# A change to a kernel

A Trainium2 kernel in Tile for eight cores. Each change is traced through the code before it is run; then its result is given, and at the end why.

## The inputs

From the reference program:

~~~python
kernel_name = 'mk_cond_resid_d2_seqx_r4_e79b26'
~~~

The reference program's inputs, by name, type and shape, before any split over the cores:

~~~text
x: bfloat16 [2, 1024, 256]
cond_1024: bfloat16 [2, 256]
L0_cond_W_in: bfloat16 [256, 256]
L0_cond_b_in: bfloat16 [256]
L0_cond_Wih0: bfloat16 [768, 256]
L0_cond_Whh0: bfloat16 [768, 256]
L0_cond_bih0: bfloat16 [768]
L0_cond_bhh0: bfloat16 [768]
L0_cond_Wih1: bfloat16 [768, 256]
L0_cond_Whh1: bfloat16 [768, 256]
L0_cond_bih1: bfloat16 [768]
L0_cond_bhh1: bfloat16 [768]
L0_cond_W_out: bfloat16 [256, 256]
L0_cond_b_out: bfloat16 [256]
L0_cond_W_gate: bfloat16 [256, 256]
L0_cond_b_gate: bfloat16 [256]
L1_cond_router_W: bfloat16 [512, 8]
L1_cond_router_bias: bfloat16 [8]
L1_cond_w1: bfloat16 [256, 512]
L1_cond_w3: bfloat16 [256, 512]
L1_cond_w2: bfloat16 [512, 256]
L1_cond_W1e: bfloat16 [8, 256, 256]
L1_cond_W2e: bfloat16 [8, 256, 256]
~~~

## The kernel

This version passes the check below.

~~~python
import contextlib
import ml_dtypes
import numpy as np
import concourse.bass as bass
import concourse.tile as tile
from concourse import mybir
from concourse.masks import make_identity
BF = mybir.dt.bfloat16
F32 = mybir.dt.float32
ACT = mybir.ActivationFunctionType
ALU = mybir.AluOpType
AX = mybir.AxisListType
W = 32
OWN = 256
N = W + OWN
NB = 4
CB = N // NB
K1 = 5
K2 = 5
TOL = 2.0 ** -6
def input_shard_spec():
    return {}
def kernel(tc, ins, outs):
    nc = tc.nc
    pid = nc.partition_id()
    x = ins["x"].rearrange("b t c -> (b t) c")
    cond = ins["cond_1024"]
    out = outs[0].rearrange("b t c -> (b t) c")
    p0 = lambda k: ins["L0_cond_" + k]
    p1 = lambda k: ins["L1_cond_" + k]
    mask = np.zeros((8, 128), np.float32)
    mask[0::4] = 30000.0
    maskt = nc.inline_tensor(mask.astype(ml_dtypes.bfloat16), name="first_mask")
    sb = np.zeros((17, 2, 6, CB), np.float32)
    for i in range(2):
        sb[i, :, i] = sb[6 + i, :, i] = 1.0
        sb[2 + i, :, 2 + i] = sb[8 + i, :, 2 + i] = 1.0
        sb[4 + i, :, 4 + i] = 1.0
        sb[12, 0, 2 + i, :W] = 1.0
    selbt = nc.inline_tensor(sb.astype(ml_dtypes.bfloat16), name="bias_rows")
    sm_ = np.zeros((17, 2, N), np.float32)
    for i in range(2):
        sm_[13 + i, i] = sm_[15 + i, i] = 1.0
    selmt = nc.inline_tensor(sm_.astype(ml_dtypes.bfloat16), name="mix_rows")
    with contextlib.ExitStack() as st:
        cp = st.enter_context(tc.tile_pool(name="const", bufs=1))
        wk = st.enter_context(tc.tile_pool(name="work", bufs=2))
        gp = st.enter_context(tc.tile_pool(name="psum", bufs=1, space=bass.MemoryType.PSUM))
        def bank(name, shape, dt=F32, tag="m", bufs=2):
            return gp.tile(shape, dt, name=name, tag=tag, bufs=bufs)
        warm = cp.tile([128, 512], BF, name="warm")
        nc.vector.memset(warm[:], 0.0)
        ident = cp.tile([128, 128], BF, name="ident")
        nc.vector.memset(ident[:], 0.0)
        make_identity(nc, ident[:], nomemset=True)
        nc.scalar.preload_act_table(ACT.Sigmoid)
        def raw(name, n_o):
            return cp.tile([128, n_o, 256], BF, name=name)
        def load(eng, t, ap):
            eng.dma_start(out=t, in_=ap.rearrange("(o p) c -> p o c", p=128))
        win_r, wo_r, wg_r = raw("win_r", 2), raw("wo_r", 2), raw("wg_r", 2)
        wih_r = [[raw("wih0a", 3), raw("wih0b", 3)], [raw("wih1a", 3), raw("wih1b", 3)]]
        whh_r = [[raw("whh0a", 3), raw("whh0b", 3)], [raw("whh1a", 3), raw("whh1b", 3)]]
        x_tok = raw("x_tok", 2)
        x_hal = cp.tile([W, 256], BF, name="x_hal")
        vec = [cp.tile([17, 128], BF, name=f"vec{l}") for l in range(2)]
        selb = cp.tile([17, 2, 6, CB], BF, name="selb")
        selm = cp.tile([17, 2, N], BF, name="selm")
        ctxb = cp.tile([128, 256], BF, name="ctxb")
        rb = cp.tile([128, 8], BF, name="rb")
        rw = cp.tile([128, 4, 8], BF, name="rw")
        w1 = cp.tile([128, 2, 512], BF, name="w1")
        w3 = cp.tile([128, 2, 512], BF, name="w3")
        w2 = cp.tile([128, 4, 256], BF, name="w2")
        w1e = cp.tile([128, 16, 256], BF, name="w1e")
        w2e = cp.tile([128, 16, 256], BF, name="w2e")
        def vload(eng, dst, ap):
            eng.dma_start(out=dst, in_=ap.rearrange("(r c) -> r c", c=128))
        bat = pid // 4
        load(nc.scalar, win_r[:], p0("W_in"))
        load(nc.scalar, wih_r[0][0][:], p0("Wih0")[0:384, :])
        nc.sync.dma_start(out=x_tok[:], in_=x[bass.ds(pid * OWN, OWN), :].rearrange("(o p) c -> p o c", p=128))
        hoff = ((pid + 7) % 8) * OWN + (OWN - W)
        nc.sync.dma_start(out=x_hal[:], in_=x[bass.ds(hoff, W), :])
        nc.scalar.dma_start(out=selm[:], in_=selmt[:, :, :])
        vload(nc.gpsimd, vec[0][13:15, :], p0("b_in"))
        vload(nc.gpsimd, vec[0][0:6, :], p0("bih0"))
        vload(nc.gpsimd, vec[0][6:12, :], p0("bhh0"))
        nc.sync.dma_start(out=vec[0][15:17, :], in_=cond[bass.ds(bat, 1), :].rearrange("a (r c) -> (a r) c", c=128))
        nc.sync.dma_start(out=vec[0][12:13, :], in_=maskt[bass.ds(pid, 1), :])
        load(nc.sync, wih_r[0][1][:], p0("Wih0")[384:768, :])
        nc.scalar.dma_start(out=selb[:], in_=selbt[:, :, :, :])
        load(nc.sync, whh_r[0][0][:], p0("Whh0")[0:384, :])
        load(nc.sync, whh_r[0][1][:], p0("Whh0")[384:768, :])
        vload(nc.gpsimd, vec[1][0:6, :], p0("bih1"))
        vload(nc.gpsimd, vec[1][6:12, :], p0("bhh1"))
        vload(nc.gpsimd, vec[1][13:15, :], p0("b_gate"))
        vload(nc.gpsimd, vec[1][15:17, :], p0("b_out"))
        nc.sync.dma_start(out=vec[1][12:13, :], in_=maskt[bass.ds(pid, 1), :])
        for i in range(2):
            load(nc.sync, wih_r[1][i][:], p0("Wih1")[i * 384:(i + 1) * 384, :])
            load(nc.sync, whh_r[1][i][:], p0("Whh1")[i * 384:(i + 1) * 384, :])
        nc.sync.dma_start(out=ctxb[:], in_=cond[bass.ds(bat, 1), :].broadcast_to([128, 256]))
        load(nc.sync, wg_r[:], p0("W_gate"))
        load(nc.sync, wo_r[:], p0("W_out"))
        nc.gpsimd.dma_start(out=rb[:], in_=p1("router_bias").rearrange("(a c) -> a c", a=1).broadcast_to([128, 8]))
        nc.gpsimd.dma_start(out=rw[:], in_=p1("router_W").rearrange("(k p) e -> p k e", p=128))
        load(nc.sync, w1[:], p1("w1"))
        load(nc.sync, w3[:], p1("w3"))
        load(nc.sync, w2[:], p1("w2"))
        nc.sync.dma_start(out=w1e[:], in_=p1("W1e").rearrange("e (k p) c -> p (e k) c", p=128))
        nc.sync.dma_start(out=w2e[:], in_=p1("W2e").rearrange("e (k p) c -> p (e k) c", p=128))
        for i in range(8):
            pw = bank("pw", [128, 512])
            nc.tensor.matmul(pw[:], lhsT=warm[:, 0:128], rhs=warm[:], start=True, stop=True)
        cpy = {"act": nc.scalar.copy, "dve": nc.vector.tensor_copy}
        def transpose_w(name, parts, engs, tags=("m", "m")):
            m = parts[0].shape[1]
            t = cp.tile([128, 2, len(parts) * m * 128], BF, name=name)
            for i, r in enumerate(parts):
                pt = bank("pt", [128, 2, m, 128], BF, tag=tags[i], bufs=2 if tags[i] == "m" else 1)
                for k in range(2):
                    for q in range(m):
                        nc.tensor.transpose(pt[:, k, q, :], r[:, q, k * 128:(k + 1) * 128], ident[:])
                cpy[engs[i]](out=t[:, :, i * m * 128:(i + 1) * m * 128], in_=pt[:].rearrange("p k q c -> p k (q c)"))
            return t
        winT = transpose_w("winT", [win_r], ("act",))
        xT = cp.tile([128, 2, N], BF, name="xT")
        for k in range(2):
            pt = bank("ptx", [128, N], BF, tag=f"pa{k}", bufs=1)
            for a in range(2):
                nc.tensor.transpose(pt[:, W + a * 128:W + (a + 1) * 128], x_tok[:, a, k * 128:(k + 1) * 128], ident[:])
            nc.tensor.transpose(pt[:, 0:W], x_hal[:, k * 128:(k + 1) * 128], ident[0:W, 0:W])
            cpy[("dve", "act")[k]](out=xT[:, k, :], in_=pt[:])
        mix = cp.tile([128, 2, N], BF, name="mix")
        for o in range(2):
            pm = bank("pm", [128, N], tag=f"pb{o}", bufs=1)
            for k in range(2):
                nc.tensor.matmul(pm[:], lhsT=winT[:, k, o * 128:(o + 1) * 128], rhs=xT[:, k, :], start=(k == 0), stop=False)
            nc.tensor.matmul(pm[:], lhsT=vec[0][:], rhs=selm[:, o, :], start=False, stop=True)
            nc.scalar.activation(out=mix[:, o, :], in_=pm[:], func=ACT.Tanh)
        XG = [cp.tile([128, 8, N], BF, name=f"xg{l}") for l in range(2)]
        wihT = [transpose_w("wih0T", wih_r[0], ("dve", "act")), None]
        whhT = [None, None]
        cols = cp.tile([128, 2, 17], F32, name="cols")
        def columns(l):
            pv = bank("pv", [128, 18], BF)
            nc.tensor.transpose(pv[:, 0:17], vec[l][:], ident[0:17, 0:17])
            nc.scalar.copy(out=cols[:, l], in_=pv[:, 0:17])
            for o in range(2):
                nc.vector.tensor_scalar(out=XG[l][:, 2 + o, :], in0=warm[:, 0:N], scalar1=cols[:, l, 10 + o:11 + o], scalar2=None, op0=ALU.add)
        HB = [[cp.tile([128, 2, CB + 2], BF, name=f"hb{l}{j}") for j in range(NB)] for l in range(2)]
        ZB = [cp.tile([128, 2, CB + 2], BF, name=f"zb{j}") for j in range(NB)]
        BB = [cp.tile([128, 2, CB + 2], BF, name=f"bb{j}") for j in range(NB)]
        for j in range(NB):
            nc.gpsimd.memset(ZB[j][:, :, 0:2], 0.0)
            nc.gpsimd.memset(BB[j][:, :, 0:2], 0.0)
        blk = lambda j: slice(j * CB, (j + 1) * CB)
        flat = lambda t: t[:].rearrange("p c t -> p (c t)")
        HL = [[cp.tile([128, 2, CB + 2], BF, name=f"hl{l}{j}") for j in range(NB)] for l in range(2)]
        diff = [cp.tile([128, NB, 2, CB], BF, name=f"diff{l}") for l in range(2)]
        chk = cp.tile([128, 10], F32, name="chk")
        steps = [(l, it, j) for l, K in ((0, K1), (1, K2)) for it in range(K) for j in range(NB)]
        live = {}
        def put(s):
            if s >= len(steps):
                return
            l, it, j = steps[s]
            pa = bank(f"pa{j}", [128, 4, CB], tag=f"pa{s % 3}", bufs=1)
            pb = bank(f"pb{j}", [128, 4, CB], tag=f"pb{s % 3}", bufs=1)
            if it == 0:
                v = 0 if j == 0 else 1
                nc.tensor.matmul(pa[:, 0:2], lhsT=vec[l][:], rhs=selb[:, v, 0:2], start=True, stop=False, skip_group_check=True)
                nc.tensor.matmul(pb[:], lhsT=vec[l][:], rhs=selb[:, v, 2:6], start=True, stop=False, skip_group_check=True)
            else:
                nc.tensor.matmul(pa[:], lhsT=ident[:], rhs=XG[l][:, 0:4, blk(j)], start=True, stop=False, skip_group_check=True)
                nc.tensor.matmul(pb[:], lhsT=ident[:], rhs=XG[l][:, 4:8, blk(j)], start=True, stop=False, skip_group_check=True)
            live[s] = dict(pa=pa, pb=pb)
        def project(s):
            l, it, j = steps[s]
            pa, pb = live[s]["pa"], live[s]["pb"]
            for o in (0, 1, 4, 5, 2, 3) if it else range(6):
                dst = pa[:, o] if o < 2 else pa[:, o - 2] if it and o >= 4 else pb[:, o - 2]
                for k in range(2):
                    if it:
                        w, h = whhT[l], HB[l][j][:, k, 1:CB + 1]
                    else:
                        w, h = wihT[l], (HL[0][j][:, k, 2:] if l else mix[:, k, blk(j)])
                    nc.tensor.matmul(dst, lhsT=w[:, k, o * 128:(o + 1) * 128], rhs=h, start=False, stop=(k == 1), skip_group_check=True)
        def reset(s):
            l, it, j = steps[s]
            d = live[s]
            d["r"] = wk.tile([128, 2, CB], BF, name=f"r{j}")
            nc.scalar.activation(out=d["r"][:], in_=d["pa"][:, 0:2], func=ACT.Sigmoid)
        def update(s):
            l, it, j = steps[s]
            d = live[s]
            nc.scalar.activation(out=ZB[j][:, :, 2:], in_=d["pb"][:, 0:2], func=ACT.Sigmoid)
            d["zc"] = wk.tile([128, 2, CB], BF, name=f"zc{j}")
            nc.gpsimd.tensor_scalar(out=d["zc"][:], in0=ZB[j][:, :, 2:], scalar1=-1.0, scalar2=1.0, op0=ALU.mult, op1=ALU.add)
            if it == 0:
                nc.scalar.copy(out=XG[l][:, 4:8, blk(j)], in_=d["pb"][:])
        def times(s):
            l, it, j = steps[s]
            d = live[s]
            d["t"] = wk.tile([128, 2, CB], BF, name=f"t{j}")
            nc.vector.tensor_mul(out=d["t"][:], in0=d["pa"][:, 2:4] if it else XG[l][:, 2:4, blk(j)], in1=d["r"][:])
            if it == 0:
                nc.vector.tensor_copy(out=XG[l][:, 0:2, blk(j)], in_=d["pa"][:, 0:2])
        def join(s):
            d = live[s]
            nc.tensor.matmul(d["pb"][:, 2:4], lhsT=ident[:], rhs=d["t"][:], start=False, stop=True, skip_group_check=True)
        def candidate(s):
            j = steps[s][2]
            d = live[s]
            d["n"] = wk.tile([128, 2, CB], BF, name=f"n{j}")
            nc.scalar.activation(out=d["n"][:], in_=d["pb"][:, 2:4], func=ACT.Tanh)
        def blend(s):
            j = steps[s][2]
            d = live[s]
            nc.vector.tensor_mul(out=BB[j][:, :, 2:], in0=d["zc"][:], in1=d["n"][:])
        def scan(s):
            l, it, j = steps[s]
            h = (HL if it == (K1, K2)[l] - 1 else HB)[l][j]
            nc.vector.tensor_tensor_scan(out=flat(h), data0=flat(ZB[j]), data1=flat(BB[j]), initial=0.0, op0=ALU.mult, op1=ALU.add)
            if j + 1 < NB:
                nc.gpsimd.tensor_copy(out=BB[j + 1][:, :, 1:2], in_=h[:, :, CB + 1:CB + 2])
            live.pop(s)
        def record(l):
            for j in range(NB):
                nc.gpsimd.tensor_tensor(out=diff[l][:, j], in0=HL[l][j][:, :, 2:], in1=HB[l][j][:, :, 2:], op=ALU.subtract)
            nc.vector.tensor_reduce(out=chk[:, l:l + 1], in_=diff[l][:].rearrange("p j c t -> p (j c t)"), axis=AX.X, op=ALU.max, apply_absolute_value=True)
            nc.gpsimd.tensor_copy(out=chk[:, 2 + 2 * l:4 + 2 * l], in_=HL[l][NB - 1][:, :, CB + 1])
            nc.gpsimd.tensor_copy(out=chk[:, 6 + 2 * l:8 + 2 * l], in_=HL[l][0][:, :, W + 1])
        jobs = {}
        def later_transpose(name, parts):
            t = cp.tile([128, 2, 768], BF, name=name)
            def piece(i, k):
                pt = bank("pt", [128, 3, 128], BF)
                for q in range(3):
                    nc.tensor.transpose(pt[:, q, :], parts[i][:, q, k * 128:(k + 1) * 128], ident[:])
                nc.vector.tensor_copy(out=t[:, k, i * 384:(i + 1) * 384], in_=pt[:].rearrange("p q c -> p (q c)"))
            return t, [lambda i=i, k=k: piece(i, k) for i in range(2) for k in range(2)]
        columns(0)
        whhT[0] = transpose_w("whh0T", whh_r[0], ("act", "dve"))
        wihT[1], pieces = later_transpose("wih1T", wih_r[1])
        whhT[1], more = later_transpose("whh1T", whh_r[1])
        for i, f in enumerate(pieces + more + [lambda: columns(1)]):
            jobs[4 + i] = f
        ident3 = cp.tile([128, 128], BF, name="ident3")
        sel = cp.tile([8, 8, 128], BF, name="sel")
        iota8 = cp.tile([128, 8], F32, name="iota8")
        ctxc = cp.tile([128, 2, 128], BF, name="ctxc")
        gs = cp.tile([128, 2], F32, name="gs")
        woT = cp.tile([128, 2, 256], BF, name="woT")
        def gate_sum(o):
            junk = wk.tile([128, 256], BF, name="junk")
            nc.vector.scalar_tensor_tensor(out=junk[:], in0=wg_r[:, o], scalar=1.0, in1=ctxb[:], op0=ALU.mult, op1=ALU.mult, accum_out=gs[:, o:o + 1])
        def gate_end():
            nc.gpsimd.tensor_add(out=gs[:], in0=gs[:], in1=cols[:, 1, 13:15])
            nc.scalar.activation(out=gs[:], in_=gs[:], func=ACT.Sigmoid)
            nc.gpsimd.tensor_scalar(out=gs[:], in0=gs[:], scalar1=1.0, scalar2=None, op0=ALU.add)
        def out_w(k):
            pt = bank("pwo", [128, 2, 128], BF)
            for o in range(2):
                nc.tensor.transpose(pt[:, o, :], wo_r[:, o, k * 128:(k + 1) * 128], ident[:])
            nc.scalar.activation(out=woT[:, k, :], in_=pt[:].rearrange("p o c -> p (o c)"), func=ACT.Copy, scale=gs[:, k:k + 1])
        late = [lambda: gate_sum(0), lambda: gate_sum(1), gate_end, lambda: out_w(0), lambda: out_w(1)]
        late += [lambda: nc.gpsimd.tensor_scalar(out=ident3[:], in0=ident[:], scalar1=3.0, scalar2=None, op0=ALU.mult),
                 lambda: nc.gpsimd.iota(iota8[:], pattern=[[1, 8]], base=0, channel_multiplier=0, allow_small_or_imprecise_dtypes=True)]
        late += [lambda k=k: nc.gpsimd.tensor_copy(out=ctxc[:, k], in_=cols[:, 0, 15 + k:16 + k].broadcast_to([128, 128])) for k in range(2)]
        late += [lambda i=i: nc.gpsimd.tensor_copy(out=sel[:, 4 * i:4 * i + 4], in_=ident[0:8, 4 * i:4 * i + 4].unsqueeze(2).broadcast_to([8, 4, 128])) for i in range(2)]
        for i, f in enumerate(late):
            jobs[4 * K1 + 4 + i] = f
        E = mybir.EngineType
        S = len(steps)
        with tc.manual_schedule(engines={E.PE, E.Activation, E.DVE, E.Pool}):
            put(0)
            for i in range(S + 2):
                if i < S:
                    project(i)
                    reset(i)
                    update(i)
                if 0 <= i - 1 < S:
                    join(i - 1)
                    candidate(i - 1)
                if i < S:
                    times(i)
                if 0 <= i - 2:
                    scan(i - 2)
                if 0 <= i - 1 < S:
                    blend(i - 1)
                put(i + 1)
                if i in jobs:
                    jobs[i]()
        f2 = lambda n: cp.tile([128, 2, 8], F32, name=n)
        w8 = lambda ap: ap.broadcast_to([128, 2, 8])
        he = [cp.tile([128, 2, OWN], BF, name=f"he{e}") for e in range(8)]
        hg = [cp.tile([128, 2, OWN], BF, name=f"hg{e}") for e in range(8)]
        x2 = cp.tile([128, 2, OWN], BF, name="x2")
        x2l = cp.tile([128, 2, OWN], BF, name="x2l")
        s, ss, mx, ixf, m0, m1, sm, mh = (f2(n) for n in ("s", "ss", "mx", "ixf", "m0", "m1", "sm", "mh"))
        ix = cp.tile([128, 2, 8], mybir.dt.uint32, name="ix")
        den, ok, hf = (cp.tile([128, 2], F32, name=n) for n in ("den", "ok", "hf"))
        gt = cp.tile([128, 2, 8], BF, name="gt")
        hs = cp.tile([128, 4, OWN], BF, name="hs")
        gT = cp.tile([8, OWN], BF, name="gT")
        gb = cp.tile([128, 8, OWN], BF, name="gb")
        bo = [cols[:, 1, 15:16], cols[:, 1, 16:17]]
        def moe(xs, hcols, wo, ctx, done, routed=None, warmup=False):
            pT = [bank(f"pT{o}", [128, OWN], tag=f"pa{o}", bufs=1) for o in range(2)]
            for o in range(2):
                nc.tensor.matmul(pT[o][:], lhsT=ident[:], rhs=xs[:, o], start=True, stop=False, skip_group_check=True)
            if warmup:
                pw = bank("pw", [128, 512])
                for _ in range(6):
                    nc.tensor.matmul(pw[:, 0:256], lhsT=warm[:, 0:128], rhs=warm[:, 0:256], start=True, stop=True)
            for c, n, h in hcols:
                for o in range(2):
                    for k in range(2):
                        nc.tensor.matmul(pT[o][:, c:c + n], lhsT=wo(k, o), rhs=h(k), start=False, stop=(k == 1), skip_group_check=True)
            nc.vector.tensor_scalar(out=x2[:, 0], in0=pT[0][:], scalar1=bo[0], scalar2=None, op0=ALU.add)
            nc.scalar.activation(out=x2[:, 1], in_=pT[1][:], func=ACT.Identity, bias=bo[1])
            for o in range(2):
                nc.vector.scalar_tensor_tensor(out=x2l[:, o], in0=pT[o][:], scalar=bo[o], in1=x2[:, o], op0=ALU.add, op1=ALU.subtract)
            qs = []
            def shared(half):
                q1 = bank("q1", [128, 2, OWN], tag=("pa2", "pb1")[half], bufs=1)
                q3 = bank("q3", [128, 2, OWN], tag=("pb0", "pb2")[half], bufs=1)
                for q, w in ((q1, w1), (q3, w3)):
                    for i in range(2):
                        o = 2 * half + i
                        for k in range(2):
                            nc.tensor.matmul(q[:, i], lhsT=w[:, k, o * 128:(o + 1) * 128], rhs=x2[:, k, :], start=(k == 0), stop=(k == 1))
                th = wk.tile([128, 2, OWN], BF, name="th")
                nc.scalar.activation(out=th[:], in_=q1[:], func=ACT.Tanh, scale=0.5)
                t1 = wk.tile([128, 2, OWN], F32, name="t1")
                qs.append((th, q1, q3, t1))
            def silu(n):
                half, part, i = n // 4, n // 2 % 2, n % 2
                th, q1, q3, t1 = qs[half]
                if part == 0:
                    nc.vector.scalar_tensor_tensor(out=t1[:, i], in0=th[:, i], scalar=1.0, in1=q1[:, i], op0=ALU.add, op1=ALU.mult)
                else:
                    nc.vector.scalar_tensor_tensor(out=hs[:, 2 * half + i], in0=t1[:, i], scalar=0.5, in1=q3[:, i], op0=ALU.mult, op1=ALU.mult)
            shared(0)
            pr = bank("pr", [128, 2, 8])
            for a in range(2):
                tk = slice(a * 128, (a + 1) * 128)
                ops = [(ctx(k), rw[:, 2 + k]) for k in range(2)] + [(x2[:, k, tk], rw[:, k]) for k in range(2)] + [(x2l[:, k, tk], rw[:, k]) for k in range(2)]
                for i, (lt, r) in enumerate(ops):
                    nc.tensor.matmul(pr[:, a], lhsT=lt, rhs=r, start=(i == 0), stop=(i == len(ops) - 1), skip_group_check=True)
            nc.scalar.activation(out=s[:], in_=pr[:], func=ACT.Sigmoid)
            shared(1)
            silu(0)
            silu(1)
            nc.vector.tensor_add(out=ss[:], in0=s[:], in1=w8(rb[:].unsqueeze(1)))
            for a in range(2):
                nc.vector.max(out=mx[:, a], in_=ss[:, a])
            silu(2)
            for a in range(2):
                nc.vector.max_index(out=ix[:, a], in_max=mx[:, a], in_values=ss[:, a])
            silu(3)
            nc.vector.tensor_copy(out=ixf[:], in_=ix[:])
            io = w8(iota8[:].unsqueeze(1))
            nc.vector.tensor_tensor(out=m0[:], in0=io, in1=w8(ixf[:, :, 0:1]), op=ALU.is_equal)
            nc.vector.tensor_tensor(out=m1[:], in0=io, in1=w8(ixf[:, :, 1:2]), op=ALU.is_equal)
            silu(4)
            nc.vector.tensor_add(out=m0[:], in0=m0[:], in1=m1[:])
            silu(5)
            nc.vector.tensor_mul(out=sm[:], in0=s[:], in1=m0[:])
            nc.vector.tensor_reduce(out=den[:], in_=sm[:], axis=AX.X, op=ALU.add)
            silu(6)
            nc.vector.tensor_scalar(out=ok[:], in0=den[:], scalar1=1e-9, scalar2=None, op0=ALU.is_gt)
            nc.vector.tensor_scalar(out=den[:], in0=den[:], scalar1=1e-9, scalar2=None, op0=ALU.add)
            nc.vector.tensor_scalar(out=hf[:], in0=ok[:], scalar1=-0.5, scalar2=0.5, op0=ALU.mult, op1=ALU.add)
            nc.vector.reciprocal(out=den[:], in_=den[:])
            nc.vector.tensor_mul(out=mh[:], in0=m0[:], in1=w8(hf[:].unsqueeze(2)))
            nc.vector.tensor_mul(out=den[:], in0=den[:], in1=ok[:])
            silu(7)
            for a in range(2):
                nc.vector.scalar_tensor_tensor(out=gt[:, a], in0=sm[:, a], scalar=den[:, a:a + 1], in1=mh[:, a], op0=ALU.mult, op1=ALU.add)
            tags = ("pa0", "pa1", "pa2", "pb0", "m", "m", "pa0", "pa1")
            pb_tags = ("pb1", "pb2", "pa2", "pb0")
            def expert(e):
                q = bank("qe", [128, 2, OWN], tag=tags[e], bufs=2 if tags[e] == "m" else 1)
                for i in range(2):
                    for k in range(2):
                        nc.tensor.matmul(q[:, i], lhsT=w1e[:, 2 * e + k, i * 128:(i + 1) * 128], rhs=x2[:, k, :], start=(k == 0), stop=(k == 1))
                return q
            def gelu(e, q):
                nc.scalar.activation(out=he[e][:], in_=q[:], func=ACT.Gelu)
            acc = [None, None]
            def combine(a, ops, start=False, stop=False):
                for i, (cols_, lt, r) in enumerate(ops):
                    nc.tensor.matmul(acc[a][:, cols_], lhsT=lt[:, a * 128:(a + 1) * 128], rhs=r, start=(start and i == 0), stop=(stop and i == len(ops) - 1), skip_group_check=True)
            def spread(e2):
                pb = bank("pb", [128, 2, OWN], tag=pb_tags[e2], bufs=1)
                for i in range(2):
                    nc.tensor.matmul(pb[:, i], lhsT=sel[:, 2 * e2 + i, :], rhs=gT[:], start=True, stop=True)
                nc.scalar.copy(out=gb[:, 2 * e2:2 * e2 + 2, :], in_=pb[:])
                for e in (2 * e2, 2 * e2 + 1):
                    nc.vector.tensor_mul(out=hg[e][:], in0=he[e][:], in1=gb[:, e:e + 1, :].broadcast_to([128, 2, OWN]))
            for e in range(6):
                gelu(e, expert(e))
            q6, q7 = expert(6), expert(7)
            pg = bank("pgt", [8, OWN], BF, tag="pb2", bufs=1)
            for a in range(2):
                nc.tensor.transpose(pg[:, a * 128:(a + 1) * 128], gt[:, a, :], ident[:])
            nc.vector.tensor_copy(out=gT[:], in_=pg[:])
            spread(0)
            gelu(6, q6)
            spread(1)
            gelu(7, q7)
            full = slice(0, 256)
            for a in range(2):
                acc[a] = bank("acc", [128, 256])
                combine(a, [(slice(0, 128), x2[:, 0], ident3[:]), (slice(128, 256), x2[:, 1], ident3[:])], start=True)
                combine(a, [(full, hs[:, i], w2[:, i, :]) for i in range(4)])
            second = lambda a, es, **kw: combine(a, [(full, hg[e][:, i], w2e[:, 2 * e + i, :]) for e in es for i in range(2)], **kw)
            spread(2)
            second(0, (0, 1))
            spread(3)
            second(1, (0,))
            second(0, (2, 3))
            second(1, (1,))
            second(0, (4, 5))
            second(1, (2,))
            second(0, (6, 7), stop=True)
            done(0, acc[0])
            second(1, (3, 4, 5, 6, 7), stop=True)
            done(1, acc[1])
            if routed:
                routed()
        def stepwise():
            T = 1024
            with tc.tile_pool(name="steps", bufs=1) as fp:
                xa = fp.tile([128, 16, 256], BF, name="f_xa")
                nc.sync.dma_start(out=xa[:], in_=x.rearrange("(o p) c -> p o c", p=128))
                xt = fp.tile([128, 2, 2 * T], BF, name="f_xt")
                src = fp.tile([128, 2, 2 * T], BF, name="f_src")
                ys = fp.tile([128, 2, 2 * T], BF, name="f_ys")
                xg = fp.tile([128, 6, 2 * T], BF, name="f_xg")
                for q in range(16):
                    pt = bank("f_pt", [128, 2, 128], BF)
                    for k in range(2):
                        nc.tensor.transpose(pt[:, k], xa[:, q, k * 128:(k + 1) * 128], ident[:])
                    nc.scalar.copy(out=xt[:, :, q * 128:(q + 1) * 128], in_=pt[:])
                cr = fp.tile([4, 128], BF, name="f_cr")
                nc.sync.dma_start(out=cr[:], in_=cond.rearrange("b (r c) -> (b r) c", c=128))
                cc_ = fp.tile([128, 2, 2], F32, name="f_cc")
                pc = bank("f_pc", [128, 4], BF)
                nc.tensor.transpose(pc[:], cr[:], ident[0:4, 0:4])
                nc.scalar.copy(out=cc_[:].rearrange("p b o -> p (b o)"), in_=pc[:])
                mb = fp.tile([128, 2, 2], F32, name="f_mb")
                nc.vector.tensor_tensor(out=mb[:], in0=cc_[:], in1=cols[:, 0:1, 13:15].broadcast_to([128, 2, 2]), op=ALU.add)
                gbias = fp.tile([128, 2, 6], F32, name="f_gbias")
                nc.vector.tensor_copy(out=gbias[:], in_=cols[:, :, 0:6])
                nc.vector.tensor_add(out=gbias[:, :, 0:4], in0=cols[:, :, 0:4], in1=cols[:, :, 6:10])
                for c in range(8):
                    tk = slice(c * 256, (c + 1) * 256)
                    for o in range(2):
                        pm = bank("f_pm", [128, 256])
                        for k in range(2):
                            nc.tensor.matmul(pm[:], lhsT=winT[:, k, o * 128:(o + 1) * 128], rhs=xt[:, k, tk], start=(k == 0), stop=(k == 1))
                        nc.scalar.activation(out=src[:, o, tk], in_=pm[:], func=ACT.Tanh, bias=mb[:, c // 4, o:o + 1])
                hf32 = fp.tile([128, 2, 2], F32, name="f_h")
                hbf = fp.tile([128, 2, 2], BF, name="f_hb")
                rz = fp.tile([128, 4, 2], F32, name="f_rz")
                nn = fp.tile([128, 2, 2], F32, name="f_n")
                at = lambda t, lo, hi, i: t[:].rearrange("p o (b t) -> p o b t", b=2)[:, lo:hi, :, bass.ds(i, 1)]
                for l in range(2):
                    inp = (src, ys)[l]
                    for c in range(8):
                        tk = slice(c * 256, (c + 1) * 256)
                        for o in range(6):
                            pm = bank("f_pm", [128, 256])
                            for k in range(2):
                                nc.tensor.matmul(pm[:], lhsT=wihT[l][:, k, o * 128:(o + 1) * 128], rhs=inp[:, k, tk], start=(k == 0), stop=(k == 1))
                            nc.scalar.activation(out=xg[:, o, tk], in_=pm[:], func=ACT.Identity, bias=gbias[:, l, o:o + 1])
                    nc.vector.memset(hf32[:], 0.0)
                    nc.vector.memset(hbf[:], 0.0)
                    with tc.For_i(0, T, 1) as i:
                        pg = bank("f_pg", [128, 6, 2])
                        for o in range(6):
                            for k in range(2):
                                nc.tensor.matmul(pg[:, o], lhsT=whhT[l][:, k, o * 128:(o + 1) * 128], rhs=hbf[:, k, :], start=(o == 0 and k == 0), stop=(k == 1), skip_group_check=True)
                        nc.vector.tensor_tensor(out=rz[:].unsqueeze(3), in0=pg[:, 0:4].unsqueeze(3), in1=at(xg, 0, 4, i), op=ALU.add)
                        nc.scalar.activation(out=rz[:], in_=rz[:], func=ACT.Sigmoid)
                        nc.vector.tensor_tensor(out=nn[:], in0=pg[:, 4:6], in1=cols[:, l, 10:12].unsqueeze(2).broadcast_to([128, 2, 2]), op=ALU.add)
                        nc.vector.tensor_mul(out=nn[:], in0=nn[:], in1=rz[:, 0:2])
                        nc.vector.tensor_tensor(out=nn[:].unsqueeze(3), in0=nn[:].unsqueeze(3), in1=at(xg, 4, 6, i), op=ALU.add)
                        nc.scalar.activation(out=nn[:], in_=nn[:], func=ACT.Tanh)
                        nc.vector.tensor_sub(out=hf32[:], in0=hf32[:], in1=nn[:])
                        nc.vector.tensor_mul(out=hf32[:], in0=hf32[:], in1=rz[:, 2:4])
                        nc.vector.tensor_add(out=hf32[:], in0=hf32[:], in1=nn[:])
                        nc.vector.tensor_copy(out=hbf[:], in_=hf32[:])
                        nc.vector.tensor_copy(out=at(ys, 0, 2, i), in_=hbf[:].unsqueeze(3))
                wgT = transpose_w("f_wgT", [wg_r], ("act",))
                cb = fp.tile([128, 2, 2], BF, name="f_cb")
                nc.vector.tensor_copy(out=cb[:], in_=cc_[:])
                xs = fp.tile([128, 2, OWN], BF, name="f_xs")
                hcur = fp.tile([128, 2, OWN], BF, name="f_hs")
                res = fp.tile([128, 2, 256], BF, name="f_res")
                for b in range(2):
                    pgs = bank("f_pgs", [128, 2])
                    for o in range(2):
                        for k in range(2):
                            nc.tensor.matmul(pgs[:, o:o + 1], lhsT=wgT[:, k, o * 128:(o + 1) * 128], rhs=cb[:, b, k:k + 1], start=(o == 0 and k == 0), stop=(k == 1), skip_group_check=True)
                    g = fp.tile([128, 2], F32, name=f"f_g{b}")
                    nc.vector.tensor_add(out=g[:], in0=pgs[:], in1=cols[:, 1, 13:15])
                    nc.scalar.activation(out=g[:], in_=g[:], func=ACT.Sigmoid)
                    nc.vector.tensor_scalar(out=g[:], in0=g[:], scalar1=1.0, scalar2=None, op0=ALU.add)
                    wo = fp.tile([128, 2, 256], BF, name=f"f_wo{b}")
                    pt = bank("f_pwo", [128, 2, 2, 128], BF)
                    for k in range(2):
                        for o in range(2):
                            nc.tensor.transpose(pt[:, k, o, :], wo_r[:, o, k * 128:(k + 1) * 128], ident[:])
                        nc.scalar.activation(out=wo[:, k, :], in_=pt[:, k].rearrange("p o c -> p (o c)"), func=ACT.Copy, scale=g[:, k:k + 1])
                    ctx = fp.tile([128, 2, 128], BF, name=f"f_ctx{b}")
                    nc.vector.tensor_copy(out=ctx[:], in_=cc_[:, b].unsqueeze(2).broadcast_to([128, 2, 128]))
                    with tc.For_i(0, T // OWN, 1) as i:
                        nc.vector.tensor_copy(out=xs[:], in_=xt[:, :, bass.ds(b * T + i * OWN, OWN)])
                        nc.vector.tensor_copy(out=hcur[:], in_=ys[:, :, bass.ds(b * T + i * OWN, OWN)])
                        def keep(a, acc):
                            nc.vector.tensor_scalar(out=res[:, a], in0=acc[:], scalar1=1.0 / 3.0, scalar2=None, op0=ALU.mult)
                        moe(xs, [(0, OWN, lambda k: hcur[:, k, :])], lambda k, o: wo[:, k, o * 128:(o + 1) * 128], lambda k: ctx[:, k], keep)
                        nc.sync.dma_start(out=out[bass.ds(b * T + i * OWN, OWN), :].rearrange("(a p) c -> p a c", p=128), in_=res[:])
        own = ((0, W, CB),) + tuple((j, 0, CB) for j in range(1, NB))
        mine = [cp.tile([128, 256], BF, name=f"mine{a}") for a in range(2)]
        every = [cp.tile([128, 8, 256], BF, name=f"every{a}") for a in range(2)]
        chks = cp.tile([128, 8, 10], F32, name="chks")
        flag = cp.tile([1, 1], mybir.dt.int32, name="flag")
        out_a = out.rearrange("(r a p) c -> a p r c", a=2, p=128)
        with tc.collective(replica_groups=[list(range(8))], shared_outs=[every[0][:], every[1][:], chks[:]], sems=3) as cc:
            sems = cc.sems
            incs = [None, None, None]
            def routed():
                record(0)
                record(1)
                incs[2] = cc.remote_dma_broadcast_einops(chks[:], chk[:], remote_sem=sems[2], repeat="R p f -> S p R f")
            def done(a, acc):
                nc.vector.tensor_scalar(out=mine[a][:], in0=acc[:], scalar1=1.0 / 3.0, scalar2=None, op0=ALU.mult)
                incs[a] = cc.remote_dma_broadcast_einops(every[a][:], mine[a][:], remote_sem=sems[a], repeat="R p f -> S p R f")
            with tc.manual_schedule(engines={E.PE, E.Activation, E.DVE}):
                moe(xT[:, :, W:N], [(max(0, j * CB - W), b - a, lambda k, j=j, a=a, b=b: HL[1][j][:, k, 2 + a:2 + b]) for j, a, b in own],
                    lambda k, o: woT[:, k, o * 128:(o + 1) * 128], lambda k: ctxc[:, k], done, routed, warmup=True)
            cc.wait_inc(sems[2], incs[2], acquire=[chks[:]])
            for a in range(2):
                cc.wait_inc(sems[a], incs[a], acquire=[every[a][:]])
                nc.sync.dma_start(out=out_a[a], in_=every[a][:])
        seam = cp.tile([128, 2, 3, 4], F32, name="seam")
        grp = chks[:].rearrange("p (g r) f -> p g r f", g=2)
        for g in range(2):
            nc.vector.tensor_tensor(out=seam[:, g], in0=grp[:, g, 0:3, 2:6], in1=grp[:, g, 1:4, 6:10], op=ALU.subtract)
        okt = cp.tile([128, 40], F32, name="okt")
        nc.vector.tensor_scalar(out=okt[:, 0:16].rearrange("p (r f) -> p r f", f=2), in0=chks[:, :, 0:2], scalar1=TOL, scalar2=None, op0=ALU.is_le)
        nc.vector.tensor_mul(out=seam[:], in0=seam[:], in1=seam[:])
        nc.vector.tensor_scalar(out=okt[:, 16:40], in0=seam[:].rearrange("p g r f -> p (g r f)"), scalar1=TOL * TOL, scalar2=None, op0=ALU.is_le)
        okp = cp.tile([128, 2], BF, name="okp")
        nc.vector.memset(okp[:, 1:2], 1.0)
        with nc.allow_low_precision("0 or 1"):
            nc.vector.tensor_reduce(out=okp[:, 0:1], in_=okt[:], axis=AX.X, op=ALU.min)
        pf = bank("pf", [1, 1])
        nc.tensor.matmul(pf[:], lhsT=okp[:, 0:1], rhs=okp[:, 1:2], start=True, stop=True)
        nc.vector.tensor_copy(out=flag[:], in_=pf[:])
        good = nc.values_load(flag[:], min_val=0, max_val=128)
        with tc.If(good < 128):
            stepwise()
~~~

## The check

Each version is built for the chip and then run in the instruction-level simulator with its race detector on. The run must end, and the outputs must be finite and agree with the reference within bounds. A version can fail by a data race, a semaphore race, a deadlock, NaN or inf, wrong values, a read of memory that it has not written, or a refusal by the build. The simulator fills memory that was never written with NaN and refuses most reads of bytes that still belong to an earlier tile. Tile gives a tile its slot at its first write; tiles of one tag take their slots in the order in which the code first writes them, while other ready work may be reordered; a deadlock over slots is found when the kernel is built. The race detector takes semaphore waits and drains, with what follows from them, as order. Queue order serves between TensorE's matmuls and transposes, except in the row-tile case below; on another engine it does not order a compute instruction's write after an earlier compute instruction's read, whatever the distance. It also counts as data races, when nothing orders them, two engines on one PSUM bank and 32-partition quadrant, reads included; two matmuls from different row tiles of one tiling mode into one bank and quadrant; and two Pool instructions in which different Q7 cores both read or both write the same 16 partitions, the cores being counted from each operand's start partition. A wait on an engine's compute instruction covers its earlier compute instructions. Most reads of SBUF or PSUM bytes last written under another tensor's name are refused, padding included.

## Change 1, to the kernel above

~~~diff
--- before.py
+++ after.py
@@ -88,7 +88,7 @@
         vload(nc.gpsimd, vec[0][6:12, :], p0("bhh0"))
         nc.sync.dma_start(out=vec[0][15:17, :], in_=cond[bass.ds(bat, 1), :].rearrange("a (r c) -> (a r) c", c=128))
         nc.sync.dma_start(out=vec[0][12:13, :], in_=maskt[bass.ds(pid, 1), :])
-        load(nc.sync, wih_r[0][1][:], p0("Wih0")[384:768, :])
+        load(nc.scalar, wih_r[0][1][:], p0("Wih0")[384:768, :])
         nc.scalar.dma_start(out=selb[:], in_=selbt[:, :, :, :])
         load(nc.sync, whh_r[0][0][:], p0("Whh0")[0:384, :])
         load(nc.sync, whh_r[0][1][:], p0("Whh0")[384:768, :])
@@ -110,7 +110,7 @@
         load(nc.sync, w2[:], p1("w2"))
         nc.sync.dma_start(out=w1e[:], in_=p1("W1e").rearrange("e (k p) c -> p (e k) c", p=128))
         nc.sync.dma_start(out=w2e[:], in_=p1("W2e").rearrange("e (k p) c -> p (e k) c", p=128))
-        for i in range(8):
+        for i in range(7):
             pw = bank("pw", [128, 512])
             nc.tensor.matmul(pw[:], lhsT=warm[:, 0:128], rhs=warm[:], start=True, stop=True)
         cpy = {"act": nc.scalar.copy, "dve": nc.vector.tensor_copy}
@@ -124,23 +124,27 @@
                         nc.tensor.transpose(pt[:, k, q, :], r[:, q, k * 128:(k + 1) * 128], ident[:])
                 cpy[engs[i]](out=t[:, :, i * m * 128:(i + 1) * m * 128], in_=pt[:].rearrange("p k q c -> p k (q c)"))
             return t
-        winT = transpose_w("winT", [win_r], ("act",))
+        winT = transpose_w("winT", [win_r], ("dve",))
         xT = cp.tile([128, 2, N], BF, name="xT")
         for k in range(2):
             pt = bank("ptx", [128, N], BF, tag=f"pa{k}", bufs=1)
             for a in range(2):
                 nc.tensor.transpose(pt[:, W + a * 128:W + (a + 1) * 128], x_tok[:, a, k * 128:(k + 1) * 128], ident[:])
             nc.tensor.transpose(pt[:, 0:W], x_hal[:, k * 128:(k + 1) * 128], ident[0:W, 0:W])
-            cpy[("dve", "act")[k]](out=xT[:, k, :], in_=pt[:])
+            cpy[("act", "dve")[k]](out=xT[:, k, :], in_=pt[:])
         mix = cp.tile([128, 2, N], BF, name="mix")
+        pms = []
         for o in range(2):
             pm = bank("pm", [128, N], tag=f"pb{o}", bufs=1)
             for k in range(2):
                 nc.tensor.matmul(pm[:], lhsT=winT[:, k, o * 128:(o + 1) * 128], rhs=xT[:, k, :], start=(k == 0), stop=False)
             nc.tensor.matmul(pm[:], lhsT=vec[0][:], rhs=selm[:, o, :], start=False, stop=True)
-            nc.scalar.activation(out=mix[:, o, :], in_=pm[:], func=ACT.Tanh)
+            pms.append(pm)
+        for c in (slice(0, N // 2), slice(N // 2, N)):
+            for o in range(2):
+                nc.scalar.activation(out=mix[:, o, c], in_=pms[o][:, c], func=ACT.Tanh)
         XG = [cp.tile([128, 8, N], BF, name=f"xg{l}") for l in range(2)]
-        wihT = [transpose_w("wih0T", wih_r[0], ("dve", "act")), None]
+        wihT = [transpose_w("wih0T", wih_r[0], ("dve", "dve")), None]
         whhT = [None, None]
         cols = cp.tile([128, 2, 17], F32, name="cols")
         def columns(l):
@@ -242,11 +246,11 @@
                 nc.vector.tensor_copy(out=t[:, k, i * 384:(i + 1) * 384], in_=pt[:].rearrange("p q c -> p (q c)"))
             return t, [lambda i=i, k=k: piece(i, k) for i in range(2) for k in range(2)]
         columns(0)
-        whhT[0] = transpose_w("whh0T", whh_r[0], ("act", "dve"))
+        whhT[0], first = later_transpose("whh0T", whh_r[0])
         wihT[1], pieces = later_transpose("wih1T", wih_r[1])
         whhT[1], more = later_transpose("whh1T", whh_r[1])
-        for i, f in enumerate(pieces + more + [lambda: columns(1)]):
-            jobs[4 + i] = f
+        for i, f in enumerate(first + pieces + more + [lambda: columns(1)]):
+            jobs[i] = f
         ident3 = cp.tile([128, 128], BF, name="ident3")
         sel = cp.tile([8, 8, 128], BF, name="sel")
         iota8 = cp.tile([128, 8], F32, name="iota8")
@@ -307,7 +311,7 @@
         gT = cp.tile([8, OWN], BF, name="gT")
         gb = cp.tile([128, 8, OWN], BF, name="gb")
         bo = [cols[:, 1, 15:16], cols[:, 1, 16:17]]
-        def moe(xs, hcols, wo, ctx, done, routed=None, warmup=False):
+        def moe(xs, hcols, wo, ctx, done, routed=None, checked=None, warmup=False):
             pT = [bank(f"pT{o}", [128, OWN], tag=f"pa{o}", bufs=1) for o in range(2)]
             for o in range(2):
                 nc.tensor.matmul(pT[o][:], lhsT=ident[:], rhs=xs[:, o], start=True, stop=False, skip_group_check=True)
@@ -380,6 +384,8 @@
             silu(7)
             for a in range(2):
                 nc.vector.scalar_tensor_tensor(out=gt[:, a], in0=sm[:, a], scalar=den[:, a:a + 1], in1=mh[:, a], op0=ALU.mult, op1=ALU.add)
+            if routed:
+                record(0)
             tags = ("pa0", "pa1", "pa2", "pb0", "m", "m", "pa0", "pa1")
             pb_tags = ("pb1", "pb2", "pa2", "pb0")
             def expert(e):
@@ -408,6 +414,9 @@
             for a in range(2):
                 nc.tensor.transpose(pg[:, a * 128:(a + 1) * 128], gt[:, a, :], ident[:])
             nc.vector.tensor_copy(out=gT[:], in_=pg[:])
+            if routed:
+                record(1)
+                routed()
             spread(0)
             gelu(6, q6)
             spread(1)
@@ -426,12 +435,12 @@
             second(1, (1,))
             second(0, (4, 5))
             second(1, (2,))
+            if checked:
+                checked()
             second(0, (6, 7), stop=True)
             done(0, acc[0])
             second(1, (3, 4, 5, 6, 7), stop=True)
             done(1, acc[1])
-            if routed:
-                routed()
         def stepwise():
             T = 1024
             with tc.tile_pool(name="steps", bufs=1) as fp:
@@ -536,34 +545,33 @@
             sems = cc.sems
             incs = [None, None, None]
             def routed():
-                record(0)
-                record(1)
                 incs[2] = cc.remote_dma_broadcast_einops(chks[:], chk[:], remote_sem=sems[2], repeat="R p f -> S p R f")
+            def checked():
+                cc.wait_inc(sems[2], incs[2], acquire=[chks[:]])
+                seam = cp.tile([128, 2, 3, 4], F32, name="seam")
+                grp = chks[:].rearrange("p (g r) f -> p g r f", g=2)
+                for g in range(2):
+                    nc.vector.tensor_tensor(out=seam[:, g], in0=grp[:, g, 0:3, 2:6], in1=grp[:, g, 1:4, 6:10], op=ALU.subtract)
+                okt = cp.tile([128, 40], F32, name="okt")
+                nc.vector.tensor_scalar(out=okt[:, 0:16].rearrange("p (r f) -> p r f", f=2), in0=chks[:, :, 0:2], scalar1=TOL, scalar2=None, op0=ALU.is_le)
+                nc.vector.tensor_mul(out=seam[:], in0=seam[:], in1=seam[:])
+                nc.vector.tensor_scalar(out=okt[:, 16:40], in0=seam[:].rearrange("p g r f -> p (g r f)"), scalar1=TOL * TOL, scalar2=None, op0=ALU.is_le)
+                okp = cp.tile([128, 2], BF, name="okp")
+                nc.vector.memset(okp[:, 1:2], 1.0)
+                with nc.allow_low_precision("0 or 1"):
+                    nc.vector.tensor_reduce(out=okp[:, 0:1], in_=okt[:], axis=AX.X, op=ALU.min)
+                pf = bank("pf", [1, 1])
+                nc.tensor.matmul(pf[:], lhsT=okp[:, 0:1], rhs=okp[:, 1:2], start=True, stop=True)
+                nc.vector.tensor_copy(out=flag[:], in_=pf[:])
             def done(a, acc):
                 nc.vector.tensor_scalar(out=mine[a][:], in0=acc[:], scalar1=1.0 / 3.0, scalar2=None, op0=ALU.mult)
                 incs[a] = cc.remote_dma_broadcast_einops(every[a][:], mine[a][:], remote_sem=sems[a], repeat="R p f -> S p R f")
             with tc.manual_schedule(engines={E.PE, E.Activation, E.DVE}):
                 moe(xT[:, :, W:N], [(max(0, j * CB - W), b - a, lambda k, j=j, a=a, b=b: HL[1][j][:, k, 2 + a:2 + b]) for j, a, b in own],
-                    lambda k, o: woT[:, k, o * 128:(o + 1) * 128], lambda k: ctxc[:, k], done, routed, warmup=True)
-            cc.wait_inc(sems[2], incs[2], acquire=[chks[:]])
+                    lambda k, o: woT[:, k, o * 128:(o + 1) * 128], lambda k: ctxc[:, k], done, routed, checked, warmup=True)
             for a in range(2):
                 cc.wait_inc(sems[a], incs[a], acquire=[every[a][:]])
                 nc.sync.dma_start(out=out_a[a], in_=every[a][:])
-        seam = cp.tile([128, 2, 3, 4], F32, name="seam")
-        grp = chks[:].rearrange("p (g r) f -> p g r f", g=2)
-        for g in range(2):
-            nc.vector.tensor_tensor(out=seam[:, g], in0=grp[:, g, 0:3, 2:6], in1=grp[:, g, 1:4, 6:10], op=ALU.subtract)
-        okt = cp.tile([128, 40], F32, name="okt")
-        nc.vector.tensor_scalar(out=okt[:, 0:16].rearrange("p (r f) -> p r f", f=2), in0=chks[:, :, 0:2], scalar1=TOL, scalar2=None, op0=ALU.is_le)
-        nc.vector.tensor_mul(out=seam[:], in0=seam[:], in1=seam[:])
-        nc.vector.tensor_scalar(out=okt[:, 16:40], in0=seam[:].rearrange("p g r f -> p (g r f)"), scalar1=TOL * TOL, scalar2=None, op0=ALU.is_le)
-        okp = cp.tile([128, 2], BF, name="okp")
-        nc.vector.memset(okp[:, 1:2], 1.0)
-        with nc.allow_low_precision("0 or 1"):
-            nc.vector.tensor_reduce(out=okp[:, 0:1], in_=okt[:], axis=AX.X, op=ALU.min)
-        pf = bank("pf", [1, 1])
-        nc.tensor.matmul(pf[:], lhsT=okp[:, 0:1], rhs=okp[:, 1:2], start=True, stop=True)
-        nc.vector.tensor_copy(out=flag[:], in_=pf[:])
         good = nc.values_load(flag[:], min_val=0, max_val=128)
         with tc.If(good < 128):
             stepwise()
~~~

### Trace

1. Hunks in order.
 - `wih_r[0][1]` is loaded from the `nc.scalar` queue instead of `nc.sync`.
 - The warm-up loop runs 7 times instead of 8, on tag `m`.
 - `winT`, `xT` and `wih0T` swap copy engines.
 - The two `pm` tiles (`pb0`, `pb1`) are both kept, and `mix` is written in four half-width pieces.
 - `whh0T` moves from `transpose_w` to `later_transpose`; its four pieces become jobs, and jobs start at 0 instead of 4.
 - `moe` gets a `checked` argument; `record(0)` is called after `gt`, and `record(1)` and `routed()` after `gT`.
 - `checked()` runs between `second(1, (2,))` and `second(0, (6, 7), stop=True)`. It holds the wait on `sems[2]`, the seam arithmetic, and the `pf` matmul with its copy to `flag`.
 - The code after the collective that did this is removed.

2. Load and warm-up. The tile `wih_r[0][1]` still has one writer, of [128, 3, 256], and its reader is `transpose_w("wih0T", ...)`. Tile adds the wait. Seven `pw` tiles on the two `m` slots are only written, and the last accessor of each is its own matmul, so slots keep coming free on the PE. Nothing follows from the odd count.

3. Copies. `cpy["dve"]` reads a bf16 PSUM tile and writes bf16 SBUF, and a VectorE read of PSUM takes any dtype. `xT` halves k=0 on ACT and k=1 on DVE come from tags `pa0` and `pa1`, which are separate banks. This is legal and ordered by Tile.

4. `mix`. Do the two held `pm` tiles block each other? They carry tags `pb0` and `pb1`, one slot each, and both accumulations end before the tanh loop. N // 2 = 144, so the pieces are [0:144] and [144:288] for o = 0 and 1. Together they cover all 288 columns of `mix`. The later users of `pb0` and `pb1` are `put(0)` and `put(1)`, after these reads. Closed by the four activations.

5. Is `whh0T` complete before it is read? `first` has 4 pieces, `pieces` 4, `more` 4, and `columns(1)` is one: 13 jobs, keys 0 to 12. `project(s)` uses `whhT[0]` when `it` is nonzero, first at s = 4. Jobs 0 to 3 run at the ends of trips 0 to 3, and `project(4)` opens trip 4. Each piece fills `t[:, k, i * 384:(i + 1) * 384]`, so (i, k) over 2 by 2 covers [128, 2, 768].
 `wih1T` comes from jobs 4 to 7, and layer 1 begins at s = 20. `whh1T` comes from jobs 8 to 11 and is needed at s = 24. `columns(1)` is at 12, before `gate_end` at trip 26 and before `XG[1][:, 2:4]` is read at s = 20. Late jobs start at 24, so no key collides. Every reader comes after its writer in the text.

6. Slots in that loop. Each piece's `pt` on tag `m` is [128, 3, 128] bf16, which is 768 bytes in one bank. It is read by one DVE copy immediately after, and no other `m` tile stays open across trips. The PE waits at most for a copy that stands earlier in DVE order. No cycle arises.

7. `record(0)` and `record(1)` in `moe`. The Pool subtracts write `diff[l]`; `nc.vector.tensor_reduce` writes `chk[:, l:l + 1]`; Pool copies fill columns 2 to 9. That totals 10 columns, all written before the `routed()` broadcast of `chk`. HL and HB of both layers were finished in the scan loop. The Pool is not in the manual engine list here, and its inputs do not depend on later DVE work. `stepwise` passes `routed=None` and `checked=None`, so neither runs there.

8. Names in `checked()`. `incs[2]` is set by `routed()`, earlier in the same `moe` call, and `flag` and `chks` exist outside. `seam`, `okt` and `okp` are written before they are read, with `okp[:, 1:2]` from the memset and `okp[:, 0:1]` from the reduce. `okt` columns 0:16 and 16:40 are both written. The arithmetic is the same as the block removed. The wait on `chks` stands before its first read.

9. Which PSUM slot does `pf` take? `pf = bank("pf", [1, 1])` uses the defaults `tag="m", bufs=2`. The two slots of `m` at that point need to be listed.
 - Experts 4 and 5 used `m`, `m`, and both were read by `gelu(4)` and `gelu(5)` before the spreads.
 - Then `acc[a] = bank("acc", [128, 256])` for a = 0 and 1 also takes the default tag `m`. `combine(..., start=True)` writes both, so both slots belong to `acc[0]` and `acc[1]`.
 - After `second(1, (2,))`, `acc[0]` is still to receive `second(0, (6, 7), stop=True)` and then to be read by `done(0, acc[0])`. `acc[1]` still has `second(1, (3, 4, 5, 6, 7), stop=True)` and `done(1, acc[1])`.
 So neither is releasable when `checked()` is traced: `pf` is a third live tile on two slots.

10. Can the scheduler delay the `pf` matmul past `done(0, ...)`? The call to `moe` sits under `tc.manual_schedule(engines={E.PE, E.Activation, E.DVE})`, so the PE order is the code's order. In it the `pf` matmul comes before `second(0, (6, 7), stop=True)`. The `pf` matmul is the first write of `pf`, so it needs a slot. The earliest release is that of `acc[0]`, which needs the DVE read in `done(0, acc[0])`. That read needs the matmuls of `second(0, (6, 7))`, which stand behind the `pf` matmul on the PE.
 DVE closes a second loop: `nc.vector.tensor_copy(out=flag[:], in_=pf[:])` precedes the `mine[0]` tensor_scalar of `done(0, ...)` on DVE. It needs `pf`, which needs the slot that the later DVE instruction frees. Both cycles hold on every schedule.

11. Did the earlier version have this hazard? There `pf` was created after the collective, when both `done` calls had read their accumulators and both slots could be released. The move placed it inside the lifetime of both accumulators.

12. Remaining places. The wait on `sems[2]` now stands before the broadcasts that use `sems[0]` and `sems[1]`. Every core issues its `chk` broadcast before this wait, so the wait alone does not form a ring across cores. The three semaphores remain distinct. Bank exclusivity would matter for `pf` only if it got a slot, which it does not.

13. Weighing. The changed copies, jobs and record calls close. The one fault is the third `m` tile, `pf`, written while `acc[0]` and `acc[1]` hold both slots, with PE and DVE order fixed. It is certain and is met when the kernel is scheduled at build, before any simulation. The forecast is a deadlock over PSUM slots.

Verdict before the run: it deadlocks (chance of passing: 3 in 100).

### Result

The version deadlocked.

~~~text
concourse.bass_interp.DeadlockException: Deadlock detected!
Tile pf_1822 (needed by I-1823, InstMatmult from kernel.py::564) is waiting for a slot of tag 'm' of pool 'psum' (bufs=2); all of that tag's slots are held by acc_1767, acc_1774.
If the tiles on a line above must be live at the same time, raise bufs= for their tag or give some of them another tag.
Core 0, ins I-1824, InstTensorCopy from kernel.py::565 deadlocked waiting for instruction I-1823, InstMatmult from kernel.py::564 to complete in instruction I-1824
Core 0, ins I-1825, InstMatmult from kernel.py::402 deadlocked waiting for instruction I-1823, InstMatmult from kernel.py::564 to start in instruction I-1825
Core 0, ins I-1826, InstMatmult from kernel.py::402 deadlocked waiting for instruction I-1825, InstMatmult from kernel.py::402 to start in instruction I-1826
Core 0, ins I-1827, InstMatmult from kernel.py::402 deadlocked waiting for instruction I-1826, InstMatmult from kernel.py::402 to start in instruction I-1827
Core 0, ins I-1829, InstTensorScalarPtr from kernel.py::567 deadlocked waiting for instruction I-1828, InstMatmult from kernel.py::402 to complete in instruction I-1829
Core 0, ins I-1829, InstTensorScalarPtr from kernel.py::567 deadlocked waiting for instruction I-1824, InstTensorCopy from kernel.py::565 to start in instruction I-1829
Core 0, ins I-1830, InstRemoteDMABroadcastHostgenTriggerAnt from kernel.py::568 deadlocked waiting for instruction I-1829, InstTensorScalarPtr from kernel.py::567 to complete in instruction I-1830
Core 0, ins I-1832, InstMatmult from kernel.py::402 deadlocke
~~~

## Trying a fix

Steps 9 and 10 hold: `pf_1822` is `pf` in `checked()`, and `acc_1767` and `acc_1774` are `acc[0]` and `acc[1]`, holding both slots of `m`. I-1823 is its matmul. Eight banks are used, so `pf` needs another tag; `pb1` was last read in `spread(0)`.

~~~diff
--- before.py
+++ after.py
@@ -561,5 +561,5 @@
                 with nc.allow_low_precision("0 or 1"):
                     nc.vector.tensor_reduce(out=okp[:, 0:1], in_=okt[:], axis=AX.X, op=ALU.min)
-                pf = bank("pf", [1, 1])
+                pf = bank("pf", [1, 1], tag="pb1", bufs=1)
                 nc.tensor.matmul(pf[:], lhsT=okp[:, 0:1], rhs=okp[:, 1:2], start=True, stop=True)
                 nc.vector.tensor_copy(out=flag[:], in_=pf[:])
~~~

The slot of `pb1` is released by the ACT copy in `spread(0)`, which precedes `checked()` and needs nothing from it, so both cycles open. No PSUM is added, and `pb1` is not used again before `stepwise`. The remaining risk is the early wait: DVE now waits for all cores' `chk` before `done(0, ...)`. Each core sends `chk` without needing that wait, so no ring is expected, though a fault hidden by the failed build remains possible. Chance of passing: 87 in 100.

The patched version passed the check.

The run confirms that `pf` gets its slot on `pb1` and that no second fault shows in this check; the patched version was not run on a chip. The patch cures the fault and gives up no part of the change. The `pf` matmul now waits only for earlier work: the `spread(0)` copy, where the slot is concerned. `pa0` would serve as well, last read by `gelu(6, q6)`. No hunk was tested alone.

## Why change 1 failed

A tile gets its slot at its first write, and a slot is released only after its holder's last use. Under `manual_schedule` with PE and DVE listed, the code's order holds on both engines, so a first write that finds every slot of its tag held can never proceed when each releasing read needs an instruction that stands behind it. Here the read in `done(0, acc[0])` needs the matmuls of `second(0, (6, 7), stop=True)`, which stand behind the `pf` matmul on the PE, and on DVE it stands behind the copy of `pf` to `flag`; the release of `acc[1]` comes later still. That a tile gets its slot at its first write is in the check text, the order in the code. In the original kernel the `pf` lines came after the collective, when both `done` reads were past.

On a chip. The build stops while the instructions are being ordered, so no program exists and nothing reaches a chip.

The trace in hindsight. The forecast was right. Steps 9, 10 and 11, which decide it, hold. One clause of step 6 is too narrow: the `pv` tile of `columns` also takes `m` and is read by `nc.scalar.copy`, and the `pwo` tile of `out_w` takes `m` and is read by `nc.scalar.activation`. A slot wait in that loop can therefore be on ACT as well as DVE. Those reads too stand earlier in the code, so the closure holds. Step 9 decided the case by listing who holds `m`; step 10 followed both cycles, and step 11 named the earlier protection correctly. The patched version, which changes only the tag and `bufs` of `pf`, supports the closures of steps 2 to 8 and of step 12 for this check. No second fault was named, and no step rested on left-out lines.

To carry over. When a block that allocates a PSUM tile is moved into code with a fixed engine order, list the tiles of its tag that are still to be written or read at the new place. If they fill `bufs` and every read that would release one needs work behind the new tile's first write, or stands on its engine behind an instruction that needs the new tile, the new tile can never get a slot. A releasing read that merely comes later in the code, on another engine and free of such a need, can still free the slot.
